# A change to a kernel

A Trainium2 kernel in Tile for eight cores. Each change is traced through the code before it is run; then its result is given, and at the end why.

## The inputs

From the reference program:

~~~python
kernel_name = 'mk_vit_tower_d1_tok_img768_r4_0283d1'
~~~

The reference program's inputs, by name, type and shape, before any split over the cores:

~~~text
x: bfloat16 [64, 3, 224, 224]
L0_tok_gamma: bfloat16 [768]
L0_tok_beta: bfloat16 [768]
L0_tok_W: bfloat16 [192, 768]
L0_tok_b: bfloat16 [192]
L0_attn_qkv_weight: bfloat16 [576, 192]
L0_attn_proj_weight: bfloat16 [192, 192]
L0_ffn_Wg: bfloat16 [3, 192]
L0_ffn_W1: bfloat16 [3, 192, 768]
L0_ffn_b1: bfloat16 [3, 768]
L0_ffn_W2: bfloat16 [3, 768, 192]
L0_ffn_b2: bfloat16 [3, 192]
~~~

## The kernel

This version passes the check below. Parts that the changes do not touch are left out, as marked.

~~~python
import ml_dtypes
import numpy as np
import concourse.bass as bass
import concourse.tile as tile
from concourse import mybir
ALU = mybir.AluOpType
ACTF = mybir.ActivationFunctionType
AX = mybir.AxisListType
BF = mybir.dt.bfloat16
F32 = mybir.dt.float32
I32 = mybir.dt.int32
NCORE = 8
NIMG = 8
NT = 196
STEPS = 4
N2 = 2 * NT
EPS = 1e-5
ADT = 2.0
TSTEP = 18.0
LFRONT = 24.6
# ... lines 21 to 24 left out
def _consts():
    parts, off, col = {}, {}, 0
# ... lines 27 to 30 left out
        parts[name] = a
# ... lines 32 to 61 left out
def _emit(streams, order=None):
    items = [z for st in streams for z in st]
    if not order:
        order = sorted(range(len(items)), key=lambda i: items[i][0])
    for i in order:
        items[i][1]()
def _shift(st, dt):
    return [(t + dt, f) for t, f in st]
def kernel(tc, ins, outs):
    nc = tc.nc
    x, out = ins["x"], outs[0]
    V, S, P, T = nc.vector, nc.scalar, nc.gpsimd, nc.tensor
    carr, coff = _consts()
    cdram = nc.inline_tensor(carr, name="vit_consts")
    fdram = nc.inline_tensor(_fconsts(), name="vit_fconsts")
    from contextlib import ExitStack
# ... lines 78 to 87 stand in the diff
        ap_ = es.enter_context(tc.tile_pool(name="ap", bufs=1, space=bass.MemoryType.PSUM))
        def gtile(shape=(128, 512), dt=F32):
            return gp.tile(list(shape), dt, name="g", tag="g")
        def ftile(shape=(128, 512), dt=F32):
            return fp_.tile(list(shape), dt, name="f", tag="f")
        def stile(shape=(128, 512), dt=F32):
            return sp.tile(list(shape), dt, name="s", tag="s")
        E = mybir.EngineType
        region = ExitStack()
# ... lines 97 to 114 stand in the diff
            o, n = coff[name]
            return ct[:, o : o + n]
        def load_x(s):
            xt, xs = xts[s % 2], xss[s % 2]
            for g in range(2):
                xi = x[2 * s + g].rearrange("c (h u q) w -> u c q h w", h=14, u=2)
                for u in range(2):
                    p0 = 64 * g + 32 * u
                    h0 = 1 if u == 0 else 0
                    for c in range(3):
                        pc = p0 + 8 * c
                        nc.sync.dma_start(out=xs[pc : pc + 8, h0 : h0 + 14, 8:232], in_=xi[1 - u, c])
                    for c in range(3):
                        pc = p0 + 8 * c
                        (nc.scalar if s == 0 else nc.sync).dma_start(
                            out=xt[pc : pc + 8, :].rearrange("p (h w) -> p h w", h=14), in_=xi[u, c])
# ... lines 131 to 167 stand in the diff
                    else:
                        S.activation(out=dst, in_=src, func=ACTF.Identity, bias=wmean[:, h : h + 1])
        wtok = cp.tile([128, 16, 2, 128], BF, name="wtok")
        P.memset(wtok[:, :, 1, 96:128], 1.0)
        def prep_tok(pp):
            def f():
                ps = stile([128, 2, 193])
                for a in range(2):
                    for h in range(2):
                        T.matmul(ps[:, a, :], lhsT=wc[:, h, 2 * pp + a].rearrange("p a b -> p (a b)"), rhs=C(f"cm{h}")[0:96],
                                 start=(h == 0), stop=(h == 1))
                S.mul(out=wtok[:, 2 * pp : 2 * pp + 2, 0, 0:96], in_=ps[:, :, 0:96], mul=1.0 / 192)
                S.mul(out=wtok[:, 2 * pp : 2 * pp + 2, 1, 0:97], in_=ps[:, :, 96:193], mul=1.0 / 192)
            return f
        ONES = C("ones")
        ONESF = fc[:, 0:128]
        def newton(v, y, p, outs_):
            ops = [lambda: V.tensor_scalar(out=y.bitcast(I32), in0=v.bitcast(I32), scalar1=-0.5, scalar2=1596981241.0,
                                           op0=ALU.mult, op1=ALU.add)]
            def step(c1, c2, dsts):
                ops.append(lambda: V.tensor_tensor(out=p, in0=y, in1=y, op=ALU.mult))
                ops.append(lambda: V.scalar_tensor_tensor(out=p, in0=p, scalar=c1, in1=v, op0=ALU.mult, op1=ALU.mult))
# ... lines 190 to 196 left out
        same = lambda a: a
        vps = []
        for i in range(2):
            vp = cp.tile([98, 2, 2, 12, 17], BF, name=f"vp{i}")
            P.memset(vp[:, :, :, :, 16:17], 1.0)
            vps.append(vp)
        rps = []
        for i in range(2):
            rp = cp.tile([98, 4, 4, 32], BF, name=f"rp{i}")
            P.memset(rp[:], 0.0)
            rps.append(rp)
        vrs = []
        for i in range(2):
            vr = cp.tile([128, 416], F32, name=f"vr{i}")
            P.memset(vr[96:128, 392:416], 1.0)
            vrs.append(vr)
        hs = [cp.tile([97, 2, N2], BF, name=f"h{s}") for s in range(STEPS)]
        h2s = [cp.tile([98, 2, N2], BF, name=f"hh{s}") for s in range(STEPS)]
        x2s = [cp.tile([97, 2, N2], BF, name=f"x2{s}") for s in range(STEPS)]
        oTs = [cp.tile([96, 2, N2], BF, name=f"oT{s}") for s in range(STEPS)]
        for s in range(STEPS):
            V.memset(x2s[s][96:97, :, :], 1.0)
            V.memset(h2s[s][96:98, :, :], 1.0)
        cb = cp.tile([97, 2], F32, name="cb")
        wqkvT = cp.tile([96, 2, 576], BF, name="wqkvT")
# ... lines 222 to 230 stand in the diff
            for half, n in ((0, 96), (1, 97)):
                pc = gtile()
                for h in range(2):
                    T.matmul(pc[0:n, 0:1], lhsT=C(f"cm{h}")[0:96, 96 * half : 96 * half + n], rhs=bw[:, h : h + 1],
                             start=(h == 0), stop=(h == 1))
                V.tensor_scalar(out=cb[0:n, half : half + 1], in0=pc[0:n, 0:1], scalar1=1.0 / 192, scalar2=None, op0=ALU.mult)
        def prep_qkv():
            for ch in range(2):
                for a in range(2):
                    ps = gtile()
                    for k3 in range(3):
                        k = 3 * a + k3
                        T.matmul(ps[0:96, 96 * k3 : 96 * k3 + 96], lhsT=wq_n[:, k, 96 * ch : 96 * ch + 96],
                                 rhs=(C("hc")[0:96] if k < 4 else C("ident")[0:96, 0:96]), start=True, stop=True)
                    S.copy(out=wqkvT[:, ch, 288 * a : 288 * a + 288], in_=ps[0:96, 0:288])
        def prep_proj():
            for ih in range(2):
                ps = gtile()
                for h in range(2):
                    T.matmul(ps[0:96, 0:193], lhsT=wp_n[:, h, 96 * ih : 96 * ih + 96], rhs=C(f"cm{h}")[0:96],
                             start=(h == 0), stop=(h == 1))
                S.mul(out=wpT[:, ih, :], in_=ps[0:96, 0:193], mul=1.0 / 192)
        fd = {}
        def front_dve(s):
# ... lines 255 to 271 stand in the diff
                else:
                    V.tensor_tensor(out=t2[:], in0=st["t"][:], in1=st["t"][:], op=ALU.mult)
                if s + 2 < STEPS:
                    load_x(s + 2)
            return [i_q, i_d, i_t, i_t2]
        qh = {}
        CH = [slice((c // 2) * NT + c % 2, (c // 2 + 1) * NT, 2) for c in range(4)]
        def chain(t0, dt, thunks):
            return [(t0 + dt * k, f) for k, f in enumerate(thunks)]
        def small(w, n, *names):
            return [wk.tile([98, 4] + ([n] if n else []), F32, name=f"{m}{w}", tag=f"{m}{w}") for m in names]
        def bcast(st, r, n, parity, t0):
            def dg(c):
                def f():
                    if "dg" not in st:
                        st["dg"] = wk.tile([98, 4, 98], BF, name="dg", tag="dg")
                    V.tensor_scalar(out=st["dg"][:, c, :], in0=C("ident")[0:98, 0:98], scalar1=st[r][:, c : c + 1], scalar2=None, op0=ALU.mult)
                return f
            def mm(c):
                def f():
                    if "pb" not in st:
                        st["pb"] = gtile()
                    T.matmul(st["pb"][0:n, CH[c] if parity else slice(98 * c, 98 * c + 98)], lhsT=ONES[0:98, 0:n],
                             rhs=st["dg"][:, c, :], start=True, stop=True)
                return f
            def cpy():
                st["rb"] = wk.tile([97, N2], BF, name="rb", tag="rb")
# ... lines 299 to 319 stand in the diff
                if "pt" not in st:
                    st["pt"] = [ftile([128, 2, NT]) for _ in range(2)]
                return st["pt"]
            def tok(blk, n, k0):
                def f():
                    tv = fd[s]["t"][:].rearrange("p (n k) -> p k n", k=16)
                    for k in range(k0, k0 + 4):
                        for g in range(2):
                            T.matmul(pt()[g][0:n, blk, :], lhsT=wtok[64 * g : 64 * g + 64, k, blk, 0:n],
                                     rhs=tv[64 * g : 64 * g + 64, k, :], start=(k == 0), stop=(k == 15))
                return f
            def tok2(k0):
                def f():
                    t2v = fd[s]["t2"][:].rearrange("p (n k) -> p k n", k=16)
                    for k in range(k0, k0 + 4):
                        for g in range(2):
                            T.matmul(pt()[g][96:128, 0, :], lhsT=ONES[64 * g : 64 * g + 64, 0:32],
                                     rhs=t2v[64 * g : 64 * g + 64, k, :], start=(k == 0), stop=(k == 15))
                return f
            items = chain(0.0, 0.02, [tok(1, 128, k) for k in (0, 4, 8, 12)])
            items += chain(2.7, 0.02, [tok2(k) for k in (0, 4, 8, 12)])
# ... lines 341 to 347 stand in the diff
            def c_var():
                for g in range(2):
                    sl = slice(g * NT, (g + 1) * NT)
# ... lines 351 to 357 stand in the diff
            def c_v3():
                V.tensor_scalar(out=v[96:128], in0=st["vt"][96:128].rearrange("p (b q) -> p b q", q=32)[:, :, 0],
                                scalar1=0.0, scalar2=EPS, op0=ALU.max, op1=ALU.add)
            def c_dg():
                st["dg"] = wk.tile([128, 13, 32], BF, name="dg0", tag="dg0")
                V.tensor_tensor(out=st["dg"][96:128], in0=C("ident")[96:128, 96:128].unsqueeze(1).to_broadcast([32, 13, 32]),
                                in1=r0[96:128].unsqueeze(2).to_broadcast([32, 13, 32]), op=ALU.mult)
            def c_rbm():
                st["pb"] = gtile()
                T.matmul(st["pb"][0:97, 0:N2], lhsT=ONES[96:128, 0:97],
                         rhs=st["dg"][96:128].rearrange("p b q -> p (b q)")[:, 0:N2], start=True, stop=True)
            def c_rbc():
                st["rb"] = wk.tile([97, N2], BF, name="rb", tag="rb")
                S.copy(out=st["rb"][:], in_=st["pb"][0:97, 0:N2])
            ln = [(3.4, c_ms), (5.7, c_var), (6.3, c_vt)]
            if not redo:
                ln += chain(6.9, 0.2, [c_v3] + newton(v[96:128], y[96:128], p[96:128], [(r0[96:128], same)]))
            ln += [(8.6, c_dg), (9.1, c_rbm), (9.7, c_rbc)]
            def c_h(g):
                def f():
                    h = hs[s]
                    sl = slice(g * NT, (g + 1) * NT)
                    V.tensor_tensor(out=h[:, :, sl], in0=st["pt"][g][0:97, :, :],
                                    in1=st["rb"][:, sl].unsqueeze(1).to_broadcast([97, 2, NT]), op=ALU.mult)
# ... lines 382 to 386 left out
            def c_sq():
                h = hs[s]
                st["sq"] = wk.tile([96, 2, N2], BF, name="sq", tag="sq")
                V.tensor_tensor(out=st["sq"][:], in0=h[0:96], in1=h[0:96], op=ALU.mult)
            th = 10.2
            ln += [(th, c_h(0)), (th + 0.5, c_h(1)), (th + 1.0, c_cb)]
            n_redo = len(ln)
            ln += [(th + 2.4, c_sq)]
            def qk_mm(b):
# ... lines 396 to 402 stand in the diff
                                 start=(hf == 0), stop=(hf == 1))
                return f
            def qk_cp(b):
                return lambda: S.copy(out=st["qk"][:, b, :], in_=st["pq", b][0:96, 0:N2])
            def qk_sq(b):
                return lambda: S.activation(out=st["sqk"][:, b, :], in_=st["pq", b][0:96, 0:N2], func=ACTF.Square)
# ... lines 409 to 411 left out
            def s_q(c):
                def f():
                    if "spq" not in st:
                        st["spq"] = gtile([128, 4, 25])
                    for b in range(4):
                        T.matmul(st["spq"][0:98, c, 6 * b : 6 * b + 6], lhsT=st["sqk"][:, b, CH[c]], rhs=C("selq")[0:96],
                                 start=True, stop=True)
                    for hf in range(2):
                        T.matmul(st["spq"][0:98, c, 24:25], lhsT=st["sq"][:, hf, CH[c]], rhs=ONES[0:96, 0:1],
                                 start=(hf == 0), stop=(hf == 1))
# ... lines 422 to 440 left out
                def f():
                    if "rT" not in st:
                        st["rT"] = gtile([128, N2], BF)
                    T.transpose(st["rT"][:, 98 * c : 98 * c + 98], rp[:, c].rearrange("p a b -> p (a b)"), C("ident")[0:98, 0:98])
# ... lines 445 to 463 left out
                def f():
                    for dst, b, var_ in pair:
                        st["pb", dst] = stile()
                    for dst, b, var_ in pair:
                        T.matmul(st["pb", dst][0:96, 0:N2], lhsT=C(f"selb{var_}")[32 * b : 32 * b + 32, :],
                                 rhs=st["r"][32 * b : 32 * b + 32, :], start=True, stop=True)
                return f
            def qn_ev(dst, b):
                return lambda: V.tensor_tensor(out=qh[s][:, dst, :], in0=st["pb", dst][0:96, 0:N2], in1=st["qk"][:, b, :], op=ALU.mult)
            def v_mm(i):
                def f():
                    st["pv", i] = gtile()
                    for j in range(2):
                        for hf in range(2):
                            T.matmul(st["pv", i][0:98, 192 * j : 192 * j + 192], lhsT=hs[s][0:96, hf, CH[2 * i + j]],
                                     rhs=wqkvT[:, hf, 384:576], start=(hf == 0), stop=(hf == 1))
                return f
            def v_cp(i):
                def f():
                    for j in range(2):
                        S.activation(out=vps[s % 2][:, i, j, :, 0:16],
                                     in_=st["pv", i][0:98, 192 * j : 192 * j + 192].rearrange("p (h d) -> p h d", h=12),
                                     func=ACTF.Copy, scale=st["r1"][:, 2 * i + j : 2 * i + j + 1])
# ... lines 487 to 493 left out
        def attention(s, i):
# ... lines 495 to 497 left out
            def scores(k):
                def f():
                    if "es" not in st:
                        st["es"] = p1.tile([98, 2, 12, NT], BF, name="es", tag="es")
                    qn = qh[s]
                    pair = tiles[2 * k : 2 * k + 2]
                    for z in pair:
                        st[z] = stile()
                    for ab in range(2):
                        for hf, j, rt in pair:
                            T.matmul(st[hf, j, rt][0:98, ab * NT : (ab + 1) * NT],
                                     lhsT=qn[32 * rt : 32 * rt + 32, 2 + 2 * ab + hf, CH[2 * i + j]],
                                     rhs=qn[32 * rt : 32 * rt + 32, hf, tk], start=True, stop=True)
                return f
            def expo(k):
                def f():
                    hf, j, rt = tiles[k]
                    hb = 3 * hf + rt
                    S.activation(out=st["es"][:, j, 2 * hb : 2 * hb + 2, :].rearrange("p a n -> p (a n)"),
                                 in_=st[tiles[k]][0:98, 0:N2], func=ACTF.Exp, scale=0.25)
                return f
            def avs(g):
                def f():
                    if "av" not in st:
                        st["av"] = ap_.tile([128, 2, 204], F32, name="av", tag="av")
                    for hd in range(6 * g, 6 * g + 6):
                        for qc in range(2):
                            for j in range(2):
                                T.matmul(st["av"][:, qc, 17 * hd : 17 * hd + 17], lhsT=st["es"][:, j, hd, 68 * qc : 68 * qc + 128],
                                         rhs=vps[s % 2][:, i, j, hd, :], start=(j == 0), stop=(j == 1))
                return f
            def norm():
                rc = wk.tile([128, 24], F32, name="rc", tag="rc")
                avv = st["av"][:].rearrange("p c (h e) -> p (c h) e", e=17)
                V.reciprocal(out=rc[:].unsqueeze(2), in_=avv[:, :, 16:17])
                o = wk.tile([128, 24, 16], BF, name="o", tag="o")
                V.tensor_tensor(out=o[:], in0=avv[:, :, 0:16], in1=rc[:].unsqueeze(2).to_broadcast([128, 24, 16]), op=ALU.mult)
                st["o"] = o
            def back():
                ov = st["o"][:].rearrange("p (c h) d -> p c (h d)", c=2)
                st["oT"] = gtile([128, 2, NT], BF)
                for qc in (1, 0):
                    for hf in range(2):
                        T.transpose(st["oT"][0:96, hf, 68 * qc : 68 * qc + 128], ov[:, qc, 96 * hf : 96 * hf + 96], C("ident"))
            def back2():
                V.tensor_copy(out=oTs[s][:, :, tk], in_=st["oT"][0:96])
            o = []
            for k in range(6):
                o += [(k * ADT / 1.5, scores(k)), (k * ADT / 1.5 + 0.1, expo(2 * k)), (k * ADT / 1.5 + 0.11, expo(2 * k + 1))]
            return o + [(2 * ADT + 0.6, avs(0)), (4 * ADT + 0.6, avs(1)), (4 * ADT + 2.0, norm), (4 * ADT + 3.0, back), (4 * ADT + 3.1, back2)]
# ... lines 548 to 554 stand in the diff
                    T.matmul(sc[0:98, 0:NT], lhsT=qn[32 * rt : 32 * rt + 32, hf, CH[2 * i + jq]],
                             rhs=qn[32 * rt : 32 * rt + 32, 2 + 2 * ab + hf, i * NT : (i + 1) * NT], start=True, stop=True)
# ... lines 557 to 568 stand in the diff
                        T.matmul(av[0:98, 0:17], lhsT=eT[:, j, :], rhs=vps[s % 2][:, i, j, hd, :], start=(j == 0), stop=(j == 1))
                    rc = wk.tile([98, 1], F32, name="rcm", tag="rcm")
                    V.reciprocal(out=rc[:], in_=av[0:98, 16:17])
                    V.tensor_scalar(out=o[:, hd, :], in0=av[0:98, 0:16], scalar1=rc[:, 0:1], scalar2=None, op0=ALU.mult)
                oT = gtile([128, 2, 98], BF)
                for hf in range(2):
                    T.transpose(oT[0:96, hf, :], o[:].rearrange("p h d -> p (h d)")[:, 96 * hf : 96 * hf + 96], C("ident")[0:98, 0:98])
                V.tensor_copy(out=oTs[s][:, :, CH[2 * i + jq]], in_=oT[0:96])
        w1 = ins["L0_ffn_W1"]
        w2 = ins["L0_ffn_W2"]
# ... lines 579 to 585 stand in the diff
            def proj(half, n):
                def f():
                    st["pp", half] = gtile()
                    for ih in range(2):
                        T.matmul(st["pp", half][0:n, 0:N2], lhsT=wpT[:, ih, 96 * half : 96 * half + n], rhs=oT[:, ih, :],
                                 start=(ih == 0), stop=(ih == 1))
                return f
            def resid(half, n):
                return lambda: V.tensor_tensor(out=h2[0:n, half, :], in0=st["pp", half][0:n, 0:N2], in1=h[0:n, half, :], op=ALU.add)
            def p_sq():
                st["sq"] = wk.tile([96, 2, N2], BF, name="sq", tag="sq")
                V.tensor_tensor(out=st["sq"][:], in0=h2[0:96], in1=h2[0:96], op=ALU.mult)
            def stats():
                st["sps"] = gtile([128, 4, 4])
                for c in range(4):
                    for hf in range(2):
                        T.matmul(st["sps"][0:98, c, 1:4], lhsT=h2[0:96, hf, CH[c]], rhs=wgT[:, hf, :], start=(hf == 0), stop=(hf == 1))
                for c in range(4):
                    for hf in range(2):
                        T.matmul(st["sps"][0:98, c, 0:1], lhsT=st["sq"][:, hf, CH[c]], rhs=ONES[0:96, 0:1], start=(hf == 0), stop=(hf == 1))
# ... lines 606 to 618 left out
            if s not in gate:
                gate[s] = (cp.tile([128, 2], I32, name=f"gi{s}"), cp.tile([128, 2], F32, name=f"gw{s}"),
                           [cp.tile([98, 384], BF, name=f"rw{s}{i}") for i in range(2)])
# ... lines 622 to 634 left out
            def rwi(i):
                return lambda: P.tensor_scalar(out=ri[i][0:97, :], in0=C("res")[0:97], scalar1=iwf[0:97, i : i + 1], scalar2=None, op0=ALU.mult)
            gch = [
                lambda: V.tensor_reduce(out=m[:], in_=st["pl"][:], axis=AX.X, op=ALU.max),
                lambda: V.tensor_tensor(out=df[:], in0=st["pl"][:], in1=m[:].unsqueeze(2).to_broadcast([128, 2, 3]), op=ALU.subtract),
                lambda: S.activation(out=e[:], in_=df[:], func=ACTF.Exp, scale=1.0 / NT),
                lambda: V.tensor_scalar(out=ge[:], in0=df[:], scalar1=0.0, scalar2=None, op0=ALU.is_ge),
                lambda: V.tensor_scalar(out=a[:], in0=ge[:, :, 0], scalar1=-1.0, scalar2=1.0, op0=ALU.mult, op1=ALU.add),
                lambda: V.tensor_scalar(out=b[:], in0=ge[:, :, 1], scalar1=-1.0, scalar2=2.0, op0=ALU.mult, op1=ALU.add),
                lambda: V.tensor_tensor(out=idx[:], in0=a[:], in1=b[:], op=ALU.mult),
                lambda: V.tensor_reduce(out=sm[:], in_=e[:], axis=AX.X, op=ALU.add),
# ... lines 646 to 650 left out
            o += chain(3.2, 0.2, [p_v0] + newton(v[:], y[:], p[:], [(r2[:], same)]))
            tb = 3.2 + 0.2 * 8
            gl_items = [(tb + 0.9, p_gl), (tb + 1.6, p_pl)] + chain(tb + 3.0, 0.2, gch)
            return o + bcast(st, "r2", 96, True, tb) + [(tb + 1.9, p_x2)], gl_items
        wts = {}
        def load_expert(s, i):
# ... lines 657 to 680 stand in the diff
                        dst = ps[:, a * NT : (a + 1) * NT]
                        T.matmul(dst, lhsT=w1t[0:96, 0, 128 * fb : 128 * fb + 128], rhs=x2[0:96, 0, tk], start=True, stop=False)
                        T.matmul(dst, lhsT=w1t[0:97, 1, 128 * fb : 128 * fb + 128], rhs=x2[0:97, 1, tk], start=False, stop=True)
                    S.activation(out=st["hid"][:, f0 : f0 + 2, :].rearrange("p a n -> p (a n)"), in_=ps[:, 0:N2], func=ACTF.Gelu)
                return f
            def down():
                y = ftile()
                for j in range(2):
                    dst = y[0:98, 192 * j : 192 * j + 192]
                    cs = slice(i * NT + j, (i + 1) * NT, 2)
                    T.matmul(dst, lhsT=h2[0:98, 1, cs], rhs=ri[i][0:98, 192:384], start=True, stop=False)
                    T.matmul(y[0:98, 192 * j : 192 * j + 96], lhsT=h2[0:96, 0, cs], rhs=ri[i][0:96, 0:96], start=False, stop=False)
                    for k in range(6):
# ... lines 694 to 712 stand in the diff
                f = front_dve(s)
# ... lines 714 to 727 stand in the diff
            for s in range(STEPS):
# ... lines 729 to 766 stand in the diff
~~~

## The check

Each version is built for the chip and then run in the instruction-level simulator with its race detector on. The run must end, and the outputs must be finite and agree with the reference within bounds. A version can fail by a data race, a semaphore race, a deadlock, NaN or inf, wrong values, a read of memory that it has not written, or a refusal by the build. The simulator fills memory that was never written with NaN and refuses most reads of bytes that still belong to an earlier tile. Tile gives a tile its slot at its first write; tiles of one tag take their slots in the order in which the code first writes them, while other ready work may be reordered; a deadlock over slots is found when the kernel is built.

## Change 1, to the kernel above

~~~diff
--- before.py
+++ after.py
@@ -78,10 +78,11 @@
     with ExitStack() as es:
         cp = es.enter_context(tc.tile_pool(name="cp", bufs=1))
         wk = es.enter_context(tc.tile_pool(name="wk", bufs=2))
-        ph1 = ExitStack()
-        p1 = ph1.enter_context(tc.tile_pool(name="p1", bufs=2))
-        p0s = ExitStack()
-        p0 = p0s.enter_context(tc.tile_pool(name="p0", bufs=1, side="right"))
+        p1 = es.enter_context(tc.tile_pool(name="p1", bufs=2))
+        fpw = es.enter_context(tc.tile_pool(name="fpw", bufs=4, reuse_waits="tile"))
+        fp = es.enter_context(tc.tile_pool(name="fp", bufs=2, reuse_waits="tile"))
+        pfs = ExitStack()
+        pf = pfs.enter_context(tc.tile_pool(name="pf", bufs=2, side="right"))
         gp = es.enter_context(tc.tile_pool(name="gp", bufs=2, space=bass.MemoryType.PSUM))
         fp_ = es.enter_context(tc.tile_pool(name="fq", bufs=2, space=bass.MemoryType.PSUM))
         sp = es.enter_context(tc.tile_pool(name="sp", bufs=3, space=bass.MemoryType.PSUM))
@@ -97,18 +98,19 @@
         region.enter_context(tc.manual_schedule(engines={E.PE, E.Activation, E.DVE, E.Pool, E.SP}))
         xts, xss = [], []
         for i in range(2):
-            xt = p1.tile([128, 3136], BF, name=f"xt{i}", bufs=1)
-            xs = p1.tile([128, 15, 240], BF, name=f"xs{i}", bufs=1)
+            xt = pf.tile([128, 3136], BF, name=f"xt{i}", bufs=1)
+            xs = pf.tile([128, 15, 240], BF, name=f"xs{i}", bufs=1)
             xts.append(xt)
             xss.append(xs)
         V.memset(xss[0][0:64], 0.0)
         P.memset(xss[0][64:128], 0.0)
         V.memset(xts[0][:, 0:2000], 0.0)
         P.memset(xts[0][:, 2000:3136], 0.0)
-        wn = p0.tile([96, 2, 768], BF, name="wn")
-        nc.sync.dma_start(out=wn[:], in_=ins["L0_tok_W"][:, :].rearrange("(h p) k -> p h k", p=96))
-        gam = p0.tile([96, 768], BF, name="gam")
-        nc.scalar.dma_start(out=gam[:], in_=ins["L0_tok_gamma"][:].partition_broadcast(96))
+        wn = fpw.tile([97, 2, 768], BF, name="w1t", tag="w1t")[0:96]
+        nc.sync.dma_start(out=wn, in_=ins["L0_tok_W"][:, :].rearrange("(h p) k -> p h k", p=96))
+        gb_ = fpw.tile([97, 2, 768], BF, name="w1t", tag="w1t")
+        gam, bet = gb_[0:96, 0], gb_[0:96, 1]
+        nc.scalar.dma_start(out=gam, in_=ins["L0_tok_gamma"][:].partition_broadcast(96))
         ct = cp.tile([128, carr.shape[1]], BF, name="ct")
         nc.scalar.dma_start(out=ct[:], in_=cdram[:, :])
         def C(name):
@@ -131,37 +133,37 @@
         load_x(0)
         btok = cp.tile([96, 2], BF, name="btok")
         fc = cp.tile([128, 129], F32, name="fc")
-        bet = p0.tile([96, 768], BF, name="bet")
-        wq_n = p0.tile([96, 6, 192], BF, name="wq_n")
-        wp_n = p0.tile([96, 2, 192], BF, name="wp_n")
+        wq_n = fpw.tile([128, 6, 192], BF, name="w2t", tag="w2t")[0:96]
+        wp_n = fpw.tile([128, 6, 192], BF, name="w2t", tag="w2t")[0:96, 0:2]
         wgT = cp.tile([96, 2, 3], BF, name="wgT")
-        nc.sync.dma_start(out=bet[:], in_=ins["L0_tok_beta"][:].partition_broadcast(96))
+        nc.sync.dma_start(out=bet, in_=ins["L0_tok_beta"][:].partition_broadcast(96))
         nc.sync.dma_start(out=btok[:], in_=ins["L0_tok_b"][:].rearrange("(h p) -> p h", p=96),
                           allow_slow_non_contiguous=True)
-        nc.sync.dma_start(out=wq_n[:], in_=ins["L0_attn_qkv_weight"][:, :].rearrange("(k p) c -> p k c", p=96))
+        nc.sync.dma_start(out=wq_n, in_=ins["L0_attn_qkv_weight"][:, :].rearrange("(k p) c -> p k c", p=96))
         def load_rest():
-            nc.sync.dma_start(out=wp_n[:], in_=ins["L0_attn_proj_weight"][:, :].rearrange("(k p) c -> p k c", p=96))
+            nc.sync.dma_start(out=wp_n, in_=ins["L0_attn_proj_weight"][:, :].rearrange("(k p) c -> p k c", p=96))
             nc.sync.dma_start(out=fc[:], in_=fdram[:, :])
             with nc.allow_non_contiguous_dma(reason="tiny gate weight"):
                 for h in range(2):
                     nc.sync.dma_start(out=wgT[:, h, :], in_=ins["L0_ffn_Wg"][:, 96 * h : 96 * h + 96].rearrange("e p -> p e"),
                                       allow_slow_non_contiguous=True)
-        wgm = p0.tile([96, 2, 768], F32, name="wgm")
+        wgm = [fpw.tile([97, 2, 768], BF, name="w1t", tag="w1t")[0:96].rearrange("p a b -> p (a b)").bitcast(F32) for _ in range(2)]
         wsum = cp.tile([96, 2], F32, name="wsum")
         wmean = cp.tile([96, 2], F32, name="wmean")
-        wc = p0.tile([96, 2, 16, 2, 64], BF, name="wc")
-        wcp = wc[:].rearrange("p h k a (u q) -> p (h k a u) q", u=2)
+        wce = p1.tile([98, 2, 12, NT], BF, name="es", tag="es")
+        wc = wce[0:96].rearrange("p a b c -> p (a b c)")[:, 0:4096].rearrange("p (h k a b) -> p h k a b", h=2, k=16, a=2)
+        wcp = wc.rearrange("p h k a (u q) -> p (h k a u) q", u=2)
         P.memset(wcp[:, :, 24:32], 0.0)
         P.memset(xss[1][:], 0.0)
         P.memset(xts[1][:], 0.0)
         for h in range(2):
-            V.scalar_tensor_tensor(out=wgm[:, h, :], in0=wn[:, h, :], scalar=1.0, in1=gam[:], op0=ALU.mult,
+            V.scalar_tensor_tensor(out=wgm[h], in0=wn[:, h, :], scalar=1.0, in1=gam, op0=ALU.mult,
                                    op1=ALU.mult, accum_out=wsum[:, h : h + 1])
             V.tensor_scalar(out=wmean[:, h : h + 1], in0=wsum[:, h : h + 1], scalar1=-1.0 / 768, scalar2=None, op0=ALU.mult)
         for h in range(2):
             for u in range(2):
                 for a in range(2):
-                    src = wgm[:, h, 384 * u : 384 * u + 384].rearrange("p (q k c) -> p q k c", q=8, k=16)
+                    src = wgm[h][:, 384 * u : 384 * u + 384].rearrange("p (q k c) -> p q k c", q=8, k=16)
                     dst = wc[:, h, :, a, 32 * u : 32 * u + 24].rearrange("p k (c q) -> p q k c", c=3)
                     if a == 0:
                         V.tensor_scalar(out=dst, in0=src, scalar1=wmean[:, h : h + 1], scalar2=None, op0=ALU.add)
@@ -222,9 +224,9 @@
         wpT = cp.tile([96, 2, 193], BF, name="wpT")
         def prep_bias():
             bsum = cp.tile([96, 2], F32, name="bsum")
-            scr = p0.tile([96, 768], BF, name="scr")
+            scr = fpw.tile([128, 6, 192], BF, name="w2t", tag="w2t")[0:96].rearrange("p a b -> p (a b)")[:, 0:768]
             for h in range(2):
-                V.scalar_tensor_tensor(out=scr[:], in0=wn[:, h, :], scalar=1.0, in1=bet[:], op0=ALU.mult,
+                V.scalar_tensor_tensor(out=scr, in0=wn[:, h, :], scalar=1.0, in1=bet, op0=ALU.mult,
                                        op1=ALU.mult, accum_out=bsum[:, h : h + 1])
             bw = cp.tile([96, 2], BF, name="bw")
             V.tensor_tensor(out=bw[:], in0=bsum[:], in1=btok[:], op=ALU.add)
@@ -255,17 +257,17 @@
             xt, xs = xts[s % 2], xss[s % 2]
             st = fd[s] = {}
             def i_q():
-                st["q"] = p1.tile([128, 15, 224], BF, name="q", tag="q", bufs=1)
+                st["q"] = pf.tile([128, 15, 224], BF, name="q", tag="q", bufs=1)
                 (V if s < 2 else P).tensor_tensor(out=st["q"][:], in0=xs[:, :, 0:224], in1=xs[:, :, 16:240], op=ALU.add)
             def i_d():
-                st["d"] = p1.tile([128, 3136], BF, name="d", tag="d", bufs=1)
+                st["d"] = pf.tile([128, 3136], BF, name="d", tag="d", bufs=1)
                 qf = st["q"][:].rearrange("p a b -> p (a b)")
                 V.tensor_tensor(out=st["d"][:], in0=qf[:, 0:3136], in1=qf[:, 224:3360], op=ALU.add)
             def i_t():
-                st["t"] = p1.tile([128, 3136], BF, name="t", tag="t")
+                st["t"] = pf.tile([128, 3136], BF, name="t", tag="t")
                 (V if s == 0 else P).tensor_tensor(out=st["t"][:], in0=xt[:], in1=st["d"][:], op=ALU.add)
             def i_t2():
-                t2 = st["t2"] = p1.tile([128, 3136], BF, name="t2", tag="t2")
+                t2 = st["t2"] = pf.tile([128, 3136], BF, name="t2", tag="t2")
                 if s == 0:
                     V.tensor_tensor(out=t2[:, 0:1568], in0=st["t"][:, 0:1568], in1=st["t"][:, 0:1568], op=ALU.mult)
                     S.activation(out=t2[:, 1568:3136], in_=st["t"][:, 1568:3136], func=ACTF.Square)
@@ -299,21 +301,30 @@
                 S.copy(out=st["rb"][0:n, :], in_=st["pb"][0:n, 0:N2])
             return chain(t0, 0.16, [dg(c) for c in range(4)]) + chain(t0 + 0.7, 0.08, [mm(c) for c in range(4)]) + [(t0 + 1.2, cpy)]
         okn = cp.tile([98, STEPS, 96], BF, name="okn")
-        okm = cp.tile([1, 1], F32, name="okm")
-        oki = cp.tile([1, 1], I32, name="oki")
+        okm = cp.tile([98, 2], BF, name="okm")
+        okx = cp.tile([98, 8, 2], BF, name="okx")
+        okl = cp.tile([98, 1], F32, name="okl")
+        oki = cp.tile([98, 1], I32, name="oki")
         ok = {}
         def guard():
             def count():
                 ok["ps"] = gtile()
-                T.matmul(ok["ps"][0:1, 0 : 96 * STEPS], lhsT=ONES[0:98, 0:1], rhs=okn[:].rearrange("p s n -> p (s n)"),
+                T.matmul(ok["ps"][0:98, 0 : 96 * STEPS], lhsT=ONES[0:98, 0:98], rhs=okn[:].rearrange("p s n -> p (s n)"),
                          start=True, stop=True)
             def least():
-                V.tensor_reduce(out=okm[:], in_=ok["ps"][0:1, 0 : 96 * STEPS], axis=AX.X, op=ALU.min)
+                for k in range(2):
+                    V.tensor_reduce(out=okm[:, k : k + 1], in_=ok["ps"][0:98, 0 : 96 * STEPS], axis=AX.X, op=ALU.min)
+            def share():
+                with tc.collective(replica_groups=[list(range(8))], shared_outs=[okx[:]], sems=1) as cc:
+                    (recv,) = cc.sems
+                    inc = cc.remote_dma_broadcast_einops(okx[:], okm[:], remote_sem=recv, repeat="R p f -> S p R f")
+                    cc.wait_inc(recv, inc, acquire=[okx[:]])
             def flag():
-                V.tensor_scalar(out=oki[:], in0=okm[:], scalar1=97.5, scalar2=None, op0=ALU.is_ge)
+                V.tensor_reduce(out=okl[:], in_=okx[:].rearrange("p r f -> p (r f)"), axis=AX.X, op=ALU.min)
+                V.tensor_scalar(out=oki[:], in0=okl[:], scalar1=97.5, scalar2=None, op0=ALU.is_ge)
             def load():
                 ok["reg"] = nc.values_load(oki[0:1, 0:1], min_val=0, max_val=1)
-            return [count, least, flag, load]
+            return [count, least, share, flag, load]
         def front(s, redo=False):
             st = {}
             def pt():
@@ -341,7 +352,7 @@
             items += chain(5.4, 0.02, [tok(0, 96, k) for k in (0, 4, 8, 12)])
             vr = vrs[s % 2]
             def c_ms():
-                st["ms"] = wk.tile([128, N2], F32, name="ms", tag="ms")
+                st["ms"] = wk.tile([128, N2], F32, name="ms", tag="ms", bufs=1)
                 for g in range(2):
                     S.activation(out=st["ms"][96:128, g * NT : (g + 1) * NT], in_=st["pt"][g][96:128, 1, :],
                                  func=ACTF.Square, scale=1.0 / 768)
@@ -351,7 +362,7 @@
                     V.scalar_tensor_tensor(out=vr[96:128, sl], in0=st["pt"][g][96:128, 0, :], scalar=1.0 / 768,
                                            in1=st["ms"][96:128, sl], op0=ALU.mult, op1=ALU.subtract)
             def c_vt():
-                st["vt"] = wk.tile([128, 416], F32, name="vt", tag="vt")
+                st["vt"] = wk.tile([128, 416], F32, name="vt", tag="vt", bufs=1)
                 V.transpose(out=st["vt"][96:128, :], in_=vr[96:128, :])
             if not redo:
                 v, y, p, r0 = [wk.tile([128, 13], F32, name=f"{m}n{s % 2}", tag=f"{m}n{s % 2}") for m in "vypr"]
@@ -396,7 +407,7 @@
                 def f():
                     if "qk" not in st:
                         st["qk"] = wk.tile([96, 4, N2], BF, name="qk", tag="qk")
-                        st["sqk"] = wk.tile([96, 4, N2], BF, name="sqk", tag="sqk")
+                        st["sqk"] = wk.tile([96, 4, N2], BF, name="sqk", tag="sqk", bufs=1)
                     st["pq", b] = ftile()
                     for hf in range(2):
                         T.matmul(st["pq", b][0:96, 0:N2], lhsT=wqkvT[:, hf, 96 * b : 96 * b + 96], rhs=hs[s][0:96, hf, :],
@@ -548,7 +559,7 @@
         def attention_max(s, i):
             qn = qh[s]
             for jq in range(2):
-                o = wk.tile([98, 12, 16], BF, name="om", tag="om")
+                o = wk.tile([98, 12, 16], BF, name="om", tag="om", bufs=1)
                 for hd in range(12):
                     hf, rt, ab = hd // 6, hd % 6 // 2, hd % 2
                     sc = stile()
@@ -557,12 +568,12 @@
                     mx = wk.tile([98, 1], F32, name="mx", tag="mx")
                     V.tensor_reduce(out=mx[:], in_=sc[0:98, 0:NT], axis=AX.X, op=ALU.max)
                     V.tensor_scalar(out=mx[:], in0=mx[:], scalar1=-0.25, scalar2=None, op0=ALU.mult)
-                    e = wk.tile([98, NT], BF, name="em", tag="em")
+                    e = wk.tile([98, NT], BF, name="em", tag="em", bufs=1)
                     S.activation(out=e[:], in_=sc[0:98, 0:NT], func=ACTF.Exp, scale=0.25, bias=mx[:, 0:1])
                     eTp = gtile([128, 2, 98], BF)
                     for j in range(2):
                         T.transpose(eTp[0:98, j, :], e[:, j::2], C("ident")[0:98, 0:98])
-                    eT = wk.tile([98, 2, 98], BF, name="eT", tag="eT")
+                    eT = wk.tile([98, 2, 98], BF, name="eT", tag="eT", bufs=1)
                     V.tensor_copy(out=eT[:], in_=eTp[0:98])
                     av = ftile()
                     for j in range(2):
@@ -579,7 +590,6 @@
         b1 = ins["L0_ffn_b1"]
         b2 = ins["L0_ffn_b2"]
         gate = {}
-        fpool = []
         def post(s):
             h, h2, x2, oT = hs[s], h2s[s], x2s[s], oTs[s]
             st = {}
@@ -657,24 +667,25 @@
             def f():
                 idx, w, ri = gate[s]
                 e = nc.sync.value_load(idx[0:1, i : i + 1], min_val=0, max_val=2)
-                if (s, i) not in wts:
-                    wts[s, i] = (fpw.tile([97, 2, 768], BF, name="w1t", tag="w1t"), fpw.tile([128, 6, 192], BF, name="w2t", tag="w2t"))
-                w1t, w2t = wts[s, i]
+                w1t = fpw.tile([97, 2, 768], BF, name="w1t", tag="w1t")
+                w2t = fpw.tile([128, 6, 192], BF, name="w2t", tag="w2t")
+                wts[s, i] = (w1t, w2t)
                 nc.sync.dma_start(out=w1t[0:96, :, :], in_=w1[bass.ds(e, 1)].rearrange("o (h p) f -> p (o h) f", p=96))
                 nc.sync.dma_start(out=w1t[96:97, 1, :], in_=b1[bass.ds(e, 1), :])
                 nc.sync.dma_start(out=w2t[:], in_=w2[bass.ds(e, 1)].rearrange("o (k p) d -> p (o k) d", p=128))
                 nc.sync.dma_start(out=ri[i][97:98, 192:384], in_=b2[bass.ds(e, 1), :])
             return f
-        def ffn(s, i, wt, ot):
+        def ffn(s, i):
             idx, w, ri = gate[s]
-            w1t, w2t = wt
+            w1t, w2t = wts[s, i]
+            ot = ots[s]
             x2, h2 = x2s[s], h2s[s]
             tk = slice(i * NT, (i + 1) * NT)
             st = {}
             def up(f0):
                 def f():
                     if "hid" not in st:
-                        st["hid"] = fpool[0].tile([128, 6, NT], BF, name="hid", tag="hid")
+                        st["hid"] = fp.tile([128, 6, NT], BF, name="hid", tag="hid")
                     ps = stile()
                     for a in range(2):
                         fb = f0 + a
@@ -694,19 +705,44 @@
                         T.matmul(dst, lhsT=st["hid"][:, k, j::2], rhs=w2t[:, k, :], start=False, stop=(k == 5))
                 V.tensor_scalar(out=ot[:, i, :], in0=y[0:98, 0:384], scalar1=w[0:98, i : i + 1], scalar2=None, op0=ALU.mult)
             return [up(0), up(2), up(4), down]
+        evp = []
+        def send(s, parts=1):
+            if not evp:
+                pfs.close()
+                evp.append(es.enter_context(tc.tile_pool(name="evp", bufs=2, side="right")))
+            n = 2 // parts
+            for i in range(0, 2, n):
+                every = evp[0].tile([98, 8, 384 * n], BF, name="every", tag=f"every{n}")
+                with tc.collective(replica_groups=[list(range(8))], shared_outs=[every[:]], sems=1) as cc:
+                    (recv,) = cc.sems
+                    inc = cc.remote_dma_broadcast_einops(every[:], ots[s][:, i : i + n].rearrange("p i f -> p (i f)"), remote_sem=recv,
+                                                         repeat="R p f -> S p R f")
+                    cc.wait_inc(recv, inc, acquire=[every[:]])
+                for k in range(n):
+                    nc.sync.dma_start(
+                        out=out[:, :, :].rearrange("(r i) (p j) d -> i p r (j d)", i=8, j=2)[2 * s + i + k],
+                        in_=every[:, :, 384 * k : 384 * k + 384])
+        ots = {}
+        fst = {}
+        def ups(s):
+            def f():
+                if s not in ots:
+                    ots[s] = fp.tile([98, 2, 384], BF, name="ot", tag="ot", bufs=4)
+                for i in range(2):
+                    fst[s, i] = ffn(s, i)
+                    for g in fst[s, i][:3]:
+                        g()
+            return f
+        def downs(s, i):
+            return lambda: fst[s, i][3]()
         for pp in range(8):
             prep_tok(pp)()
         load_x(1)
         load_rest()
         for f in front_dve(0):
             f()
-        prep_bias()
-        prep_qkv()
-        prep_proj()
-        p0s.close()
-        fpw = es.enter_context(tc.tile_pool(name="fpw", bufs=4, reuse_waits="tile", side="right"))
         TF = [TSTEP * s for s in range(STEPS)]
-        streams = []
+        streams = [[(-1.0, prep_bias), (6.0, prep_qkv), (15.0, prep_proj)]]
         for s in range(STEPS):
             tF, tA = TF[s], TF[s] + LFRONT
             if s >= 1:
@@ -714,14 +750,14 @@
                 streams.append([(tF - z, g) for z, g in zip((11.0, 9.0, 8.9, 2.0) if s == 1 else (19.0, 11.5, 11.4, 4.0), f)])
             streams += [_shift(z, tF) for z in front(s)]
             streams += [_shift(attention(s, 0), tA), _shift(attention(s, 1), tA + 4 * ADT)]
-            pa, pb = post(s)
             pt0 = tA + 8 * ADT + 3.6
+            streams += [_shift(z, pt0) for z in post(s)]
+            tl = pt0 + 14.0
+            streams.append([(tl, load_expert(s, 0)), (tl + 0.1, load_expert(s, 1)), (tl + 5.0, ups(s)), (tl + 10.0, downs(s, 0)), (tl + 10.5, downs(s, 1))])
             if s < STEPS - 1:
-                streams += [_shift(pa, pt0), _shift(pb, pt0)]
-            if s < 2:
-                streams.append([(pt0 + 14.0, load_expert(s, 0)), (pt0 + 14.1, load_expert(s, 1))])
+                streams.append([(max(tl + 14.0, TF[3] + 26.0), lambda s=s: send(s))])
         g = guard()
-        streams.append(chain(TF[3] + 23.0, 0.5, g[:3]) + [(TF[3] + LFRONT + 16 * ADT, g[3])])
+        streams.append(chain(TF[3] + 23.0, 0.5, g[:3]) + [(TF[3] + LFRONT + 10 * ADT + z, g[3 + z]) for z in range(2)])
         _emit(streams, ORDER)
         region.close()
         with tc.If(ok["reg"] == 0):
@@ -729,38 +765,12 @@
                 _emit([front(s, redo=True)])
                 for i in range(2):
                     attention_max(s, i)
+                _emit(post(s))
+                for i in range(2):
+                    load_expert(s, i)()
+                ups(s)()
+                for i in range(2):
+                    downs(s, i)()
                 if s < STEPS - 1:
-                    _emit(post(s))
-                if s < 2:
-                    load_expert(s, 0)()
-                    load_expert(s, 1)()
-        _emit([pa, pb])
-        ph1.close()
-        fpool.append(es.enter_context(tc.tile_pool(name="fp", bufs=2, reuse_waits="tile")))
-        def send(s, ot):
-            every = fpool[0].tile([98, 8, 768], BF, name="every", tag="every")
-            with tc.collective(replica_groups=[list(range(8))], shared_outs=[every[:]], sems=1) as cc:
-                (recv,) = cc.sems
-                inc = cc.remote_dma_broadcast_einops(every[:], ot[:].rearrange("p i f -> p (i f)"), remote_sem=recv,
-                                                     repeat="R p f -> S p R f")
-                cc.wait_inc(recv, inc, acquire=[every[:]])
-            for i in range(2):
-                nc.sync.dma_start(
-                    out=out[:, :, :].rearrange("(r i) (p j) d -> i p r (j d)", i=8, j=2)[2 * s + i],
-                    in_=every[:, :, 384 * i : 384 * i + 384])
-        pend = []
-        for s in range(STEPS):
-            ot = fpool[0].tile([98, 2, 384], BF, name="ot", tag="ot")
-            for i in range(2):
-                if s >= 2:
-                    load_expert(s, i)()
-                it = ffn(s, i, wts[s, i], ot)
-                for f in it[:3]:
-                    f()
-                for f in pend:
-                    f()
-                pend = [it[3]]
-                if i == 1:
-                    pend.append(lambda s=s, ot=ot: send(s, ot))
-        for f in pend:
-            f()
+                    send(s)
+        send(STEPS - 1, 2)
~~~

### Trace

**Step 1. The diff in order.**
- Pools: `p1` joins `es`; `fpw` (4 slots) and `fp` (2 slots) open early; `pf` (right side) takes the image tiles; `p0` goes.
- Setup: `wn`, `gam`, `bet` and `wgm` become views of `w1t` tiles; `wq_n`, `wp_n` and `scr` views of `w2t`; `wc` a view of an `es` tile.
- `front_dve` tiles move to `pf`.
- Guard: `okm` becomes [98,2] bf16; `okx`, `okl` and a broadcast `share` are added.
- `ms`, `vt`, `sqk`, `om`, `em`, `eT` drop to one slot.
- `load_expert`, `ffn`, `ups`, `downs`, `send` run inside the main schedule; `evp` holds the received data.
- prep_bias, prep_qkv and prep_proj become timed items.
- The `If` body repeats the FFN and three sends; the last send follows it.

**Step 2. Space.** The old p1 and p0 tiles shown: xt 12544, xs 14400, q 6720, d 6272, t 12544, t2 12544, es 18816, giving 83840; p0 gives 3072+1536+1536+2304+768+6144+8192+1536 = 25088. The sum is 108928. The new sum is es 18816, fpw 4×(3072+2304) = 21504, fp 2×2352+4×1536 = 10848, pf 65024, giving 116192: growth 7264. The wk cuts return 1568+1664+3136+384+392+392 = 7536. `okx` and `okl` add at most 64 padded. The net is about 200 bytes smaller if the old peak held p1 and p0 whole. Left-out tiles prevent a full total.

The later `evp` needs 2×12288+2×6144 = 36864, under the 65024 that `pf` gives back.

**Step 3. Setup aliases.** Does a view fit its tile? `wgm` is 2×768 bf16 = 1536 elements, which `bitcast(F32)` makes 768 floats, the width `wn[:, h, :]` has. `wc` needs 2×16×2×64 = 4096 of 2×12×196 = 4704 elements. `scr` uses 768 of 1152. `wp_n` is [96,2,192]. Every `wc` column is written: 24 of each 32 by the loops, the other 8 by `P.memset(wcp[:, :, 24:32], 0.0)`. The fp32 view starts at a slot base, so it is 4-byte aligned.

**Step 4. Slots of w1t and w2t.** First writes of w1t: wn, gb_, wgm[0], wgm[1], which fills four. The fifth is the expert load at `tl` = 0+24.6+16+3.6+14 = 58.2. The last reads of wn and gb_ are in `prep_bias` at -1.0, and of wgm in the earlier setup. w2t: wq_n, wp_n, scr, then expert (0,0) as fourth; expert (0,1) takes a slot already freed: scr is last used in `prep_bias` at -1.0, and wq_n's reader `prep_qkv` is at 6.0. A middle trip: (2,0) at 94.2 needs the slot of (0,0), last read by `downs(0,0)` at 68.2. In the `If`, loads and downs alternate per step. No cycle here.

The `es` tag: wce takes one slot, free after `prep_tok`, well before attention.

**Step 5. Are prepared weights written before use?** `prep_bias` at -1.0 writes `cb` before the front items near 11; `prep_qkv` at 6.0 precedes `qk_mm`, which follows th = 10.2; `prep_proj` at 15 precedes `proj` near 44. This rests on the time sort. `ORDER` is set in lines not shown; if it were a fixed list it would be stale, but nothing printed says so.

**Step 6. PSUM slots for the moved FFN.** `ups(0)` at 63.2 takes six `s` tiles in turn. Could a score pair be pending? Attention(2) scores are at 60.6, 61.93, 63.27, and the exps of 61.93 fall at 62.03 and 62.04. So the block lands between pairs, and each `up` issues its Gelu at once. `ups(1)` at 81.2 stands the same against tA = 78.6; `ups(2)` at 99.2 comes after all scores.

`down` takes an `f` tile at 68.2 and 68.7. Front(3) has base 54; its `pt` pair is last shown in use at 64.7, with `c_cb` at 65.2. The `pq` tiles come later, at times left out. A block would need both `pq` slots held while their ACT readers stand behind an exp whose scores stand behind `down` on the PE. That cannot be computed from the printed lines; it is a residual risk, not a finding.

**Step 7. hid and ot.** `hid` has two slots: `ups(0)` fills both at 63.2, `downs` reads at 68.2 and 68.7, and `ups(1)` fills again at 81.2. `ot` has four slots for four steps. In the `If`, `if s not in ots` keeps the same tile, so the last `send` names bytes written on either path.

**Step 8. Guard across cores.** Why must it be shared? The `If` now holds collectives, so one core entering alone would wait for ever. `share` sends every `okm` to all cores, and `flag` takes the minimum over 8×2 columns, so each core gets the same `oki`. The count 98 and any integer below 256 are exact in bf16; the test is 97.5. `okm` columns 0 and 1 are both written on 98 partitions, and `ONES[0:98, 0:98]` fills 98 PSUM rows. `cc.wait_inc(recv, inc, acquire=[okx[:]])` orders the V read. Would a bf16 output offend a low-precision check? The op is min, which rounds no running sum; the Trainium skill does not state such a check.

**Step 9. pf closed, evp opened.** `send(0)` is at max(72.2, 80) = 80. The last reads of `pf` are the `tok` items of front(3), near 59.4 to 60. Does the redo read t again? `v, y, p, r0` exist only under `if not redo`, and t has two slots for four steps, so the old redo could not have read step 0's t either; `n_redo` marks a cut, though the return line is left out. Peers write `every` remotely, and the language describes ready signals that peers await, with `shared_outs` naming the buffer.

**Step 10. Sends and outputs.** s=0: n=2, tag `every2`, one broadcast, rows 2s+0 and 2s+1. s=1 at 90.2, s=2 at 108.2, each after its `downs` (86.2 and 86.7; 104.2 and 104.7). The last: parts=2, n=1, i=0 and 1, tag `every1` of width 384, k=0, rows 6 and 7. All eight rows are covered. Two broadcasts from one `ot` read disjoint halves. A redo rewrites rows 0..5 of `out` after the first DMAs; the trn2 DMA page says queue order does not order writes, so Tile's tracked wait on `out` has to, and these are ordinary DMAs under Tile.

**Step 11. Neighbours.** SP: `value_load` at `tl` follows the idx chain, which starts at pt0+3.2+1.6+3.0 and runs in 0.2 steps, ending before pt0+14. Every core issues share, send 0, send 1, send 2 in one order, so cross-core waits form no cycle. `values_load` moves to 99.6, past the flag at 98.6. One-slot `sqk`, `ms` and `vt` have uses 18 apart against lifetimes of a few units.

**Step 12. Weighing.** No step gave a certain fault. The largest doubts are the `f` slots around 68.2 (a build-time deadlock), space, and collectives inside the `If`. The riskiest new access is the remote write into `every` over old `pf` bytes; it is closed by `shared_outs=[every[:]]` with `cc.wait_inc(recv, inc, acquire=[every[:]])` and by `pfs.close()` after the last front. The forecast is a pass, with deadlock the likeliest alternative.

Verdict before the run: it passes the check (chance of passing: 66 in 100).

### Result

The version passed the check.

## Why change 1 passed

A near version deadlocked:

~~~text
concourse.bass_interp.DeadlockException: Deadlock detected!
Tile ot_2803 (needed by I-2910, InstTensorScalarPtr from kernel.py::706) is waiting for a slot of tag 'ot' (without tag= or offset=, a tile's tag is its name) of pool 'fp' (bufs=2); all of that tag's slots are held by ot_1909, ot_2425.
If the tiles on a line above must be live at the same time, raise bufs= for their tag or give some of them another tag.
Core 0, ins I-2932, InstTensorScalarPtr from kernel.py::706 deadlocked waiting for instruction I-2910, InstTensorScalarPtr from kernel.py::706 to start in instruction I-2932
[cut]
~~~

From that version to this one:

~~~diff
--- before.py
+++ after.py
@@ -560,5 +560,5 @@
             qn = qh[s]
             for jq in range(2):
-                o = wk.tile([98, 12, 16], BF, name="om", tag="om")
+                o = wk.tile([98, 12, 16], BF, name="om", tag="om", bufs=1)
                 for hd in range(12):
                     hf, rt, ab = hd // 6, hd % 6 // 2, hd % 2
@@ -569,10 +569,10 @@
                     V.tensor_reduce(out=mx[:], in_=sc[0:98, 0:NT], axis=AX.X, op=ALU.max)
                     V.tensor_scalar(out=mx[:], in0=mx[:], scalar1=-0.25, scalar2=None, op0=ALU.mult)
-                    e = wk.tile([98, NT], BF, name="em", tag="em")
+                    e = wk.tile([98, NT], BF, name="em", tag="em", bufs=1)
                     S.activation(out=e[:], in_=sc[0:98, 0:NT], func=ACTF.Exp, scale=0.25, bias=mx[:, 0:1])
                     eTp = gtile([128, 2, 98], BF)
                     for j in range(2):
                         T.transpose(eTp[0:98, j, :], e[:, j::2], C("ident")[0:98, 0:98])
-                    eT = wk.tile([98, 2, 98], BF, name="eT", tag="eT")
+                    eT = wk.tile([98, 2, 98], BF, name="eT", tag="eT", bufs=1)
                     V.tensor_copy(out=eT[:], in_=eTp[0:98])
                     av = ftile()
@@ -728,5 +728,5 @@
             def f():
                 if s not in ots:
-                    ots[s] = fp.tile([98, 2, 384], BF, name="ot", tag="ot")
+                    ots[s] = fp.tile([98, 2, 384], BF, name="ot", tag="ot", bufs=4)
                 for i in range(2):
                     fst[s, i] = ffn(s, i)
~~~

The easiest place to break is the lifetime of `ot`. `ups` creates one tile per step under `if s not in ots`, and the redo under `tc.If(ok["reg"] == 0)` calls `ups(s)` and `downs(s, i)` again. `ots[s]` already exists there, so the arm writes the first pass's tile, and `send(s)` reads it. All four tiles, steps 0 to 3, are therefore still accessed after the main schedule; the last is also read by `send(STEPS - 1, 2)`. The code sets these lifetimes. The language's rule is that a tile's release depends on all its accessors.

With two slots, step 2's first write has to wait for step 0's or step 1's tile, and the last accessors of both stand in the arm. The message says this: `ot_2803` waits for tag `ot` of `fp` (`bufs=2`), with the slots held by `ot_1909` and `ot_2425`. I-2910 and I-2932 are both `InstTensorScalarPtr` from one source line, likely the `V.tensor_scalar(out=ot[:, i, :], ...)` of `down`. `bufs=4` gives each step its own slot, so no `ot` write waits for a release.

The FFN's `w1t`, `w2t` and `hid` tiles do not outlive a pass: `load_expert` allocates `w1t` and `w2t` anew, and `ffn` starts a new `st` for `hid`. The passing run settles this for the build and simulator; a chip was not run.

The trace in hindsight. Step 7 decided it: four `ot` slots for four steps, with the redo keeping the same tile. It did not say that fewer slots would block. The result settles the doubts of step 12 in build and simulator: the `f` slots near 68.2, the space total, and that the collectives in the `If` build. Step 2's sums recount (108928, 116192, 7536), but left-out tiles keep the total open. Steps 5 and 6 rest on a time sort, though `ORDER` is not printed; step 9's point on redo reads rests on left-out lines.

To carry over. When work moves into a main schedule and a later `If` arm reuses the same tile objects, count every tile that the arm still touches as live at once and compare that count with the tag's `bufs`.
